# A change to a kernel

A Trainium2 kernel in raw Bass. Each change is traced through the code before it is run; then its result is given, and at the end why.

## The inputs

From the reference program:

~~~python
kernel_name = 'mk_decoder_preln_d2_seqx_r4_5f9f77'
~~~

The reference program's inputs, by name, type and shape:

~~~text
x: float32 [8, 112, 512]
ctx_2048: float32 [8, 375, 512]
mask_BxS2_ik0: int32 [8, 375]
mask_BxS2_bk0: bool [8, 375]
L0_attn_wq: float32 [512, 512]
L0_attn_bq: float32 [512]
L0_attn_wk: float32 [512, 512]
L0_attn_bk: float32 [512]
L0_attn_wv: float32 [512, 512]
L0_attn_bv: float32 [512]
L0_attn_wo: float32 [512, 512]
L0_attn_bo: float32 [512]
L0_xattn_Wq: float32 [512, 512]
L0_xattn_bq: float32 [512]
L0_xattn_Wk: float32 [512, 512]
L0_xattn_bk: float32 [512]
L0_xattn_Wv: float32 [512, 512]
L0_xattn_bv: float32 [512]
L0_xattn_Wo: float32 [512, 512]
L0_xattn_bo: float32 [512]
L0_xattn_ln_gamma: float32 [512]
L0_xattn_ln_beta: float32 [512]
L0_xattn_residual_scale: float32 []
L0_ffn_ln1_w: float32 [512]
L0_ffn_ln2_w: float32 [512]
L0_ffn_Wq: float32 [512, 4096]
L0_ffn_Wk: float32 [512, 512]
L0_ffn_Wv: float32 [512, 512]
L0_ffn_Wo: float32 [4096, 512]
L0_ffn_Wr: float32 [512, 32]
L0_ffn_expert_bias: float32 [32]
L0_ffn_Wg: float32 [32, 512, 256]
L0_ffn_Wu: float32 [32, 512, 256]
L0_ffn_Wd: float32 [32, 256, 512]
L0_ffn_Wsg: float32 [512, 256]
L0_ffn_Wsu: float32 [512, 256]
L0_ffn_Wsd: float32 [256, 512]
L1_attn_Wq: float32 [512, 512]
L1_attn_Wk: float32 [512, 512]
L1_attn_Wv: float32 [512, 512]
L1_attn_Wo: float32 [512, 512]
L1_attn_learnable_bias: float32 [32, 256]
L1_attn_softmax_offset: float32 [32]
L1_xattn_norm_w: float32 [512]
L1_xattn_wq: float32 [512, 512]
L1_xattn_wk: float32 [512, 512]
L1_xattn_wv: float32 [512, 512]
L1_xattn_wo: float32 [512, 512]
L1_xattn_wg: float32 [512, 512]
L1_ffn_w_gate: float32 [2048, 512]
L1_ffn_w_up: float32 [2048, 512]
L1_ffn_w_down: float32 [512, 2048]
~~~

## The kernel

This version passes the check below. Parts that the changes do not touch are left out, as marked.

~~~python
import math
from collections import namedtuple
from contextlib import ExitStack, contextmanager
import numpy as np
import concourse.bass as bass
from concourse import mybir
F32 = mybir.dt.float32
F32R = mybir.dt.float32r
BF16 = mybir.dt.bfloat16
I32 = mybir.dt.int32
U8 = mybir.dt.uint8
ALU = mybir.AluOpType
# ... lines 13 to 15 left out
B, S, D = 8, 112, 512
# ... lines 17 to 27 left out
E_MOE, TOPK, EI = 32, 8, 256
NC = EI // P
# ... lines 30 to 38 left out
RING = 5
# ... lines 40 to 47 left out
EW = 2 * KC * EI + NC * D
# ... lines 49 to 51 left out
PW = EW // NP_
# ... lines 53 to 117 left out
class Norm:
# ... lines 119 to 148 left out
    def roots(self, pool, b):
# ... lines 150 to 153 left out
        if self.kind == "ln_rms":
            pool.wait_ge(self.rstd_done, b + 1)
            pool.tensor_tensor(ssq, rstd, rstd, ALU.mult).then_inc(self.ssq_done, 1)
            pool.wait_ge(self.ssq_done, 2 * b + 1)
            pool.tensor_tensor(ssq, ssq, self.mv[:, b, 1:2], ALU.mult).then_inc(self.ssq_done, 1)
# ... lines 159 to 162 left out
    def rows(self, dve, b):
        dve.wait_ge(self.rstd_done, b + 1)
        dve.tensor_scalar(self.h[:, b, :], self.src[:, b, :], self.mv[:, b, 0:1], self.rstd[:, b:b + 1],
                          ALU.subtract, ALU.mult).then_inc(self.h_done, 1)
        if self.kind == "ln_rms":
            dve.wait_ge(self.rrms_done, b + 1)
            dve.wait_ge(self.h_done, b + 1)
            dve.scalar_tensor_tensor(self.y[:, b, :], self.h[:, b, :], self.rrms[:, b:b + 1], self.w,
                                     ALU.mult, ALU.mult).then_inc(self.y_done, 1)
# ... lines 172 to 197 left out
    def vector(self, dve):
# ... lines 199 to 226 left out
        for b in range(NT):
            dve.tensor_scalar(h[:, b, :], src[:, b, :], mv[:, b, 0:1], rstd[:, b:b + 1],
                              ALU.subtract, ALU.mult).then_inc(self.h_done, 1)
# ... lines 230 to 274 left out
def project(nc, g, norm, name, w_dram, M, out, weights, bias=None, scale=None, rope=None, value=None, also=None,
            early=None, meanwhile=None, parts=None, spill=None, needs=None,
            halve=None, attend=None):
    with ExitStack() as ctx:
        def sb(n, shape, dt=F32):
            return ctx.enter_context(nc.sbuf_tensor(f"{name}_{n}", shape, dt))
# ... lines 281 to 399 left out
        def _(pool):
# ... lines 401 to 412 left out
            def body(i, last):
# ... lines 414 to 417 left out
                for u in range(2):
                    if not last:
                        split_low(i + 1, u)
                    for t in range(NH if rope else 0):
                        r = 2 * u + t
                        pool.wait_ge(swap_done, 8 * i + 2 * r + 2)
                        pool.tensor_tensor(tokens(turned[:, r, :]), tokens(turned[:, r, :]), table(rope[1]),
                                           ALU.mult).then_inc(sin_done, 1)
# ... lines 426 to 437 left out
        def _(dve):
# ... lines 439 to 442 left out
            def body(i, last):
                for u in range(2):
                    for t in range(NH):
# ... lines 446 to 450 left out
                        if rope:
# ... lines 452 to 455 left out
                            dve.tensor_tensor(tokens(cosd[:, r, :]), tokens(bank_of(i, r)[:, 0:HT]), table(rope[0]),
                                              ALU.mult).then_inc(cos_done, 1)
                        elif bias is not None:
                            dve.tensor_scalar(dst, bank_of(i, r)[:, 0:HT], bias[:, 2 * i + u:2 * i + u + 1], scale or 1.0,
                                              ALU.add, ALU.mult).then_inc(out_done, 1)
                        else:
                            dve.tensor_scalar(dst, bank_of(i, r)[:, 0:HT], scale or 1.0, None,
                                              ALU.mult).then_inc(out_done, 1)
# ... lines 464 to 523 left out
def self_attention(nc, g, block, sem, v_lo_done, out_done, all_out, halves_done, name, low, x, qT, kT, v, v_parts, heads, scale,
                   bias, wo_dram, tables_dram, v_bias=None, wo_bias=None, sink=None, bias_in=None, halves=None, q_even=None,
                   following=None):
    SG = heads // 16
# ... lines 528 to 533 left out
    def sb(n, shape, dt=F32):
        made = nc.alloc_sbuf_tensor_at(f"{name}_{n}", shape, dt, offset=at[0])
        at[0] = (at[0] + 4 * math.prod(shape[1:]) + 31) // 32 * 32
        return made
# ... lines 538 to 640 left out
    def _(dve):
        def scale_bias_max(n, j):
# ... lines 643 to 645 left out
            dve.scalar_tensor_tensor(s_rows[:, n % 2, j, :, 0:S],
                                     ps_s[j][0:S, 0:4 * S].rearrange("p (h s) -> p h s", h=4), scale,
                                     bias(n % SG, j), ALU.mult, ALU.add).then_inc(sr_done, 1)
# ... lines 649 to 655 left out
        def heads_out(b):
# ... lines 657 to 660 left out
            for to, at in ring_parts(b):
                o = dve.tensor_tensor(oT[:, :, to], by_head(ps_o[:, 0:KC * S])[:, :, at], r_T[:, :, at], ALU.mult)
# ... lines 663 to 702 left out
        for n in range(N):
# ... lines 704 to 706 left out
            ends = n % SG == SG - 1
            if ends:
                few_inverses(b)
            for j in range(4):
                if n + 2 < N:
                    scale_bias_max(n + 2, j)
                if ends and j == 0:
                    heads_out(b)
            if ends and b:
# ... lines 716 to 816 left out
def cross_attention(nc, g, name, x, qT, ctx_dram, context, w_hi, w_lo, wo_dram, kind, k_bias=None, v_bias=None,
# ... lines 818 to 821 left out
    with ExitStack() as ctx:
        def sb(n, shape, dt=F32):
            return ctx.enter_context(nc.sbuf_tensor(f"{name}_{n}", shape, dt))
# ... lines 825 to 858 left out
        assert nc.sbuf_base <= (ROWS_AT if clip else GATE_AT - 4 * EW), (name, nc.sbuf_base, ROWS_AT if clip else GATE_AT - 4 * EW)
# ... lines 860 to 947 left out
        def _(dve):
            def keys_values(b, m):
# ... lines 950 to 963 left out
                else:
                    dve.tensor_scalar(v[:, b % 2, c, :], ps_kv[n % 2][0:CW, :], mask_cols[:, b * CK + c:b * CK + c + 1],
                                      None, ALU.mult).then_inc(kv_done, 1)
# ... lines 967 to 995 left out
            def heads_out(b):
# ... lines 997 to 1006 left out
                for to, at in ring_parts(b):
                    o = dve.tensor_tensor(oT[:, :, to], by_head(ps_o[:, 0:KC * S])[:, :, at], r_T[:, :, at], ALU.mult)
                o.then_inc(oT_done, 1)
            def rows_of(b):
                dve.wait_ge(y_done, b + 1)
                if clip:
                    dve.scalar_tensor_tensor(y_rows[:, :], ps_y[:, :], norm.rs, norm.bo_rs,
                                             ALU.mult, ALU.add).then_inc(rows_done, 1)
                else:
                    dve.tensor_tensor(y_rows[:, :], ps_y[:, :], gate[:, b, :], ALU.mult).then_inc(rows_done, 1)
            def add(b):
                dve.wait_ge(rows_done, b + 1)
                if clip:
# ... lines 1020 to 1024 left out
                    dve.scalar_tensor_tensor(scaled[:, :], y_rows[:, :], mv[:, 0:1], norm.gamma,
                                             ALU.subtract, ALU.mult).then_inc(sc_done, 1)
                else:
                    dve.tensor_tensor(x[:, b, :], x[:, b, :], y_rows[:, :], ALU.add).then_inc(add_done, 1)
            def finish(b):
                if clip:
# ... lines 1031 to 1033 left out
                    dve.scalar_tensor_tensor(x[:, b, :], scaled[:, :], rstd[:, 0:1], x[:, b, :], ALU.mult, ALU.add
# ... lines 1035 to 1289 left out
def group_attention(nc, g, name, x2, q, kT, v_parts, weights, wq_dram, wo_dram, rope, causal, refill):
# ... lines 1291 to 1297 left out
    with ExitStack() as ctx:
        def sb(n, shape, dt=F32):
            return ctx.enter_context(nc.sbuf_tensor(f"{name}_{n}", shape, dt))
# ... lines 1301 to 1390 left out
        def _(pool):
# ... lines 1392 to 1397 left out
            def sine(i):
# ... lines 1399 to 1401 left out
                pool.tensor_tensor(tokens(turned[:, i % 2, :]), tokens(turned[:, i % 2, :]), table(rope[1]),
                                   ALU.mult).then_inc(sin_done, 1)
# ... lines 1404 to 1407 left out
            def probabilities(n, u):
                pool.wait_ge(r_done, 2 * n + u + 1)
                pool.tensor_tensor(p_at(n, u), p_at(n, u), r_den[:, deep(n), u, :].unsqueeze(2).broadcast_to([S, 4, S]),
                                   ALU.mult).then_inc(pn_done, 1)
# ... lines 1412 to 1494 left out
        def _(dve):
            def cosine(i):
# ... lines 1497 to 1502 left out
                dve.tensor_tensor(tokens(q[:, m, t * HT:(t + 1) * HT]), tokens(ps_q[i % 2][:, 0:HT]), table(rope[0]),
                                  ALU.mult).then_inc(cos_done, 1)
# ... lines 1505 to 1517 left out
            def scale_mask_max(n, u):
# ... lines 1519 to 1521 left out
                dve.scalar_tensor_tensor(p_at(n, u), heads(score_bank(n, u)[0:S]), scale, causal, ALU.mult,
# ... lines 1523 to 1640 left out
                    if k == NT - 1 and h % 2 and h < GQ - 1:
                        y.then_inc(wo_free, 1)
                if to_head == GQ:
                    y.then_inc(y_done, 1)
            for i in range(GQ + 1):
                query(i)
            scores(0)
            for i in range(GQ + 1, LEAD):
                query(i)
            for n in range(N):
                if n < DEEP:
                    for u in range(2):
                        turn(n, u)
                query(unit_a(n))
                tiles_now = list(full_at(n))
                if n + 2 >= DEEP:
                    tiles_now = [(grp, k, at, at + GQ // 2) for grp, k, _, _ in tiles_now for at in (0, GQ // 2)]
                    out_rows(*tiles_now.pop(0))
                for m in softmax_in(n):
                    scores(m)
                if n + 1 >= DEEP:
                    values(n)
                for now in tiles_now:
                    out_rows(*now)
                if n + 1 < DEEP:
                    values(n)
                elif n + 1 < N:
                    for u in range(2):
                        turn(n + 1, u)
                query(unit_b(n))
            out_rows(NG - 1, NT - 1, 0, GQ)
def moe(nc, g, name, x, x_back, x2, w, wr_dram, bias, consts_dram, w_dram, rows_dram, sums_dram):
    with ExitStack() as ctx:
        def sb(n, shape, dt=F32):
            return ctx.enter_context(nc.sbuf_tensor(f"{name}_{n}", shape, dt))
        sem = ctx.enter_context(semaphores(nc, name))
        front_at = (nc.sbuf_base + 31) // 32 * 32
        scT = sb("scT", [E_MOE, T])
        score = sb("score", [P, NT, E_MOE])
        biased = sb("biased", [P, NT, E_MOE])
        replaced = sb("replaced", [P, NT, E_MOE])
        part = sb("part", [P, NT, E_MOE])
        key = sb("key", [P, NT, E_MOE])
        sb("spare_words", [P, 32])
        after_scores = (nc.sbuf_base + 31) // 32 * 32
        mc = sb("consts", [P, NMCONST])
        wr = sb("wr", [P, KC, E_MOE])
        largest = sb("largest", [P, NT, TOPK])
        assert NMCONST + KC * E_MOE + NT * TOPK >= HR
        assert 4 * (T + 5 * NT * E_MOE + 32) >= 4 * (2 * KC * P + 2 * D)
        bT = nc.alloc_sbuf_tensor_at(f"{name}_bT", [P, 2, KC, P], F32, offset=front_at)
        yb = nc.alloc_sbuf_tensor_at(f"{name}_yb", [P, 2, D], F32, offset=front_at + 4 * 2 * KC * P)
        y = sb("y", [P, NT, D])
        hT = sb("hT", [P, KC, T])
        shared = sb("shared", [P, EW])
        ring = sb("ring", [P, (RING + 1) * EW])
        mv = sb("mv", [P, NT, 2])
        ms = sb("ms", [P, NT])
        rrms = sb("rrms", [P, NT])
        total = sb("total", [P, NT])
        r_total = sb("r_total", [P, NT])
        chosen = sb("chosen", [P, NT, E_MOE], BF16)
        before = sb("before", [P, P], BF16)
        steps = sb("steps", [E_MOE, 2 * E_MOE], BF16)
        ones = sb("ones16", [P, P], BF16)
        over = sb("over", [E_MOE, T // HP])
        nb = sb("nb", [E_MOE, 1])
        nb16 = sb("nb16", [E_MOE, P], BF16)
        first = sb("first", [P, E_MOE])
        place = sb("place", [P, NT, TOPK])
        blk = sb("blk", [P, NT, TOPK])
        row = sb("row", [P, NT, TOPK])
        ended = sb("ended", [E_MOE, 1])
        past = sb("past", [E_MOE, NHC], BF16)
        etab = sb("etab", [1, NHC], I32)
        used = sb("used", [E_MOE, 1])
        used16 = sb("used16", [E_MOE, 2], BF16)
        rank = sb("rank", [E_MOE, 1])
        ranked = sb("ranked", [E_MOE, E_MOE], BF16)
        id16 = sb("id16", [E_MOE, 2], BF16)
# ... lines 1721 to 1727 stand in the diff
        one_row = sb("one_row", [P, 4, TOPK, P], F32R)
        one_blk = sb("one_blk", [P, 4, TOPK, NBC], F32R)
        assert 4 * TOPK * (P + NBC) >= 2 * EW
        upper = nc.alloc_sbuf_tensor_at(f"{name}_upper", [P, 2, EW], F32, offset=upper_at)
        spare = sb("spare", [P, NBC])
        idx = sb("idx", [P, NBC], I32)
        upper_idx = sb("upper_idx", [HP, NBC], I32)
        rows = [sb(f"slot_rows{i}", [P, HR]) for i in range(NR - 1)]
        rows.append(nc.alloc_sbuf_tensor_at(f"{name}_slot_rows{NR - 1}", [P, HR], F32, offset=after_scores))
        zero = rows[2][:, :]
        silu = sb("silu", [P, 2, EI])
        prod = sb("prod", [P, 2, EI])
        aT = sb("aT", [P, 2, NC, P])
        ps_n, ps_r = g.bank[0:4], g.bank[4:6]
        ps_gu, ps_a, ps_d, ps_t = g.bank[0:2], g.bank[2], g.bank[3:5], g.bank[5:7]
        ps_c, ps_l = g.bank[5], g.bank[7]
        ps_pos = ps_c[:, 0:NT * E_MOE].rearrange("p (b e) -> p b e", b=NT)
        ps_cnt = ps_c[0:E_MOE, 256:258]
        ps_start = ps_c[:, 260:260 + 2 * E_MOE]
        ps_end = ps_c[0:E_MOE, 328:330]
        ps_etab = ps_c[0:E_MOE, 332:332 + NHC]
        ps_rank = ps_c[0:E_MOE, 332 + NHC:334 + NHC]
        ps_rtab = g.bank[6][0:2, 0:NHC]
        ps_order = g.bank[6][0:2, 160:160 + E_MOE]
        ps_ends = g.bank[6][0:2, 192:192 + E_MOE]
        ps_used = g.bank[6][0:2, 224:224 + E_MOE]
        halves = (slice(0, HP), slice(HP, P))
        def mconst(n):
            return mc[:, MCONSTS[n][0]:MCONSTS[n][0] + MCONSTS[n][1]]
        LOADS = (NT + 1) // 2
        (consts_in, wr_in, shared_in, ring_in, rows_set, tail_set, share_set, sums_set) = map(sem, (
            "consts_in", "wr_in", "shared_in", "ring_in", "rows_set", "tail_set", "share_set", "sums_set"))
        early_in = [sem(f"early_in{h}") for h in range(LOADS)]
        late_in = [sem(f"late_in{h}") for h in range(LOADS)]
        rows_in = [sem(f"rows_in{i}") for i in range(NR)]
        summed = [sem(f"summed{i}") for i in range(4)]
        odd_in, odd_first, odd_done = map(sem, ("odd_in", "odd_first", "odd"))
        (zero_set, c16_done, aggr_done, sq_done, ms_done, rrms_done, y_done, tr_done, hT_done, x_done) = map(sem, (
            "zero", "c16", "aggr", "sq", "ms", "rrms", "y", "tr", "hT", "x"))
        (sc_done, scT_done, sct_done, sig_done, step, pos_done, nb_step, start_done, key_step, etab_done,
         or_done, list_done, idx_done) = map(sem, (
             "sc", "scT", "sct", "sig", "step", "pos", "nb_step", "start", "key_step", "etab", "or",
             "list", "idx"))
        (gu_done, silu_done, prod_done, at_done, aT_done, dn_done, add_done) = map(sem, (
            "gu", "silu", "prod", "at", "aT", "dn", "add"))
        (bt_done, bT_done, yb_done, upper_done) = map(sem, ("bt", "bT", "yb", "upper"))
        (tab_step, rank_mm, tab_mm, tabs_done, ob_done, row_done, first_sum, total_sum) = map(sem, (
            "tab_step", "rank_mm", "tab_mm", "tabs", "ob", "row", "first_sum", "total_sum"))
        block = ctx.enter_context(nc.Block())
        STEP_MASK = 2 * NT + 2
        STEP_SHARE = 2 * NT + 6
        def sums_of(n):
            return n % 2 if n < NBLK - TAIL else 0
        def pairs_in(at, n):
            return sum(sums_of(m) == at for m in range(n))
        def load_even(e, i, into, arrived):
            e.wait_ge(summed[i], 16 * pairs_in(0, NBLK))
            for h in range(LOADS):
                to = min(2 * h + 2, NT)
                e.dma_start(into[:, 2 * h:to, :],
                            sums_dram[i][2 * h * P:to * P, :].rearrange("(b s) d -> s b d", s=P)
                            ).then_inc(arrived[h], 16)
        def unit_of(b):
            return b if b < FRONT else NBLK + b
        def added_by(u):
            return min(u + 1, FRONT) + max(u - FRONT - NBLK + 1, 0)
        @block.sync
        def _(sp):
            sp.dma_start(wr[:, :, :], wr_dram).then_inc(wr_in, 16)
            sp.dma_start(mc[:, :], consts_dram).then_inc(consts_in, 16)
            sp.dma_start(shared[:, :], w_dram[E_MOE]).then_inc(shared_in, 16)
            sp.wait_ge(zero_set, 1)
            sp.dma_start(rows_dram[T:TROWS, :], zero).then_inc(tail_set, 16)
            for i in range(4):
                sp.dma_start(sums_dram[i].rearrange("(a p) d -> p a d", p=P),
                             zero[:, 0:D].unsqueeze(1).broadcast_to([P, TROWS // P, D])).then_inc(sums_set, 16)
            for b in range(NT):
                sp.wait_ge(y_done, b + 1)
                sp.dma_start(rows_dram[tile(b), 0:D], y[:, b, :]).then_inc(rows_set, 16)
            sp.wait_ge(step, STEP_SHARE)
            sp.dma_start(rows_dram[0:T, D:HR].rearrange("(b s) e -> s b e", b=NT), score[:, :, :]).then_inc(share_set, 16)
            sp.wait_ge(tabs_done, 4)
            for r in range(E_MOE):
                if r >= RING:
                    last = sp.value_load(ends[0:1, r - RING:r - RING + 1], min_val=0, max_val=NBLK)
                expert = sp.value_load(order[0:1, r:r + 1], min_val=0, max_val=E_MOE - 1)
                at = sp.value_load(slots_at[0:1, r:r + 1], min_val=0, max_val=RING * EW)
                if r:
                    sp.wait_ge(ring_in, 16 * r)
                if r >= RING:
                    sp.wait_ge(dn_done, last + FRONT)
                sp.dma_start(ring[:, bass.ds(at, EW)], w_dram[bass.ds(expert, 1)].squeeze(0)).then_inc(ring_in, 16)
# ... lines 1820 to 1860 left out
        def _(act):
# ... lines 1862 to 1901 left out
            def upper_slot(n):
                rank = act.value_load(rtab[0:1, 2 * n + 1:2 * n + 2], min_val=0, max_val=E_MOE - 1)
                slot = act.snap(rank % RING * EW)
# ... lines 1905 to 1912 left out
            def copy_upper_down(n, slot):
                if n >= 2:
                    act.wait_ge(dn_done, FRONT + n - 1)
                act.activation(upper[:, n % 2, 2 * KC * EI:EW], ring[:, bass.ds(slot + 2 * KC * EI, NC * D)],
# ... lines 1917 to 1923 left out
            act.wait_ge(tabs_done, 4)
# ... lines 1925 to 1952 left out
        def _(dve):
            def prod_shared(b):
                u = unit_of(b)
                dve.wait_ge(silu_done, u + 1)
                if u >= 2:
                    dve.wait_ge(at_done, u - 1)
                dve.tensor_tensor(prod[:, u % 2, :], ps_gu[u % 2][:, EI:2 * EI], silu[:, u % 2, :],
                                  ALU.mult).then_inc(prod_done, 1)
            def add_shared(b):
                u = unit_of(b)
                dve.wait_ge(dn_done, u + 1)
                dve.wait_ge(x_done, b + 1)
                if b >= FRONT:
                    dve.wait_ge(odd_done, b + 1)
                dve.tensor_tensor(x[:, b, :], ps_d[u % 2][:, :], x[:, b, :], ALU.add).then_inc(add_done, 1)
            def rows_of(b):
                if b >= 4:
                    dve.wait_ge(list_done, b - 3)
                dve.tensor_tensor(one_blk[:, b % 4], mconst("count")[:, 0:NBC].unsqueeze(1).broadcast_to([P, TOPK, NBC]),
                                  blk[:, b, :].unsqueeze(2).broadcast_to([P, TOPK, NBC]), ALU.is_equal).then_inc(ob_done, 1)
                dve.tensor_tensor(one_row[:, b % 4], mconst("count")[:, 0:P].unsqueeze(1).broadcast_to([P, TOPK, P]),
                                  row[:, b, :].unsqueeze(2).broadcast_to([P, TOPK, P]), ALU.is_equal).then_inc(row_done, 1)
            def choose():
                dve.wait_ge(sig_done, 1)
                dve.tensor_tensor(biased[:, :, :], score[:, :, :], bias.unsqueeze(1).broadcast_to([P, NT, E_MOE]),
                                  ALU.add).then_inc(step, 1)
                dve.wait_ge(step, 1)
                for b in range(NT):
                    dve.max(largest[:, b, :], biased[:, b, :]).then_inc(step, 1)
                for b in range(NT):
                    dve.wait_ge(step, 2 + b)
                    dve.match_replace(replaced[:, b, :], largest[:, b, :], biased[:, b, :], NEG).then_inc(step, 1)
                dve.wait_ge(step, 1 + 2 * NT)
                dve.tensor_tensor(chosen[:, :, :], biased[:, :, :], replaced[:, :, :], ALU.not_equal).then_inc(step, 1)
                dve.wait_ge(step, STEP_MASK)
                dve.tensor_tensor(part[:, :, :], chosen[:, :, :], score[:, :, :], ALU.mult).then_inc(step, 1)
                dve.wait_ge(step, STEP_MASK + 1)
                dve.tensor_reduce(total[:, :], part[:, :, :], AX_X, ALU.add).then_inc(step, 1)
                dve.wait_ge(step, STEP_MASK + 2)
                dve.reciprocal(r_total[:, :], total[:, :]).then_inc(step, 1)
                dve.wait_ge(step, STEP_MASK + 3)
                dve.tensor_tensor(score[:, :, :], part[:, :, :], r_total[:, :].unsqueeze(2).broadcast_to([P, NT, E_MOE]),
                                  ALU.mult).then_inc(step, 1)
            def count_blocks():
                dve.wait_ge(pos_done, 1)
                dve.tensor_copy(nb[:, :], ps_cnt[:, 0:1]).then_inc(nb_step, 1)
                dve.wait_ge(nb_step, 1)
                dve.tensor_scalar(over[:, :], mconst("halves")[0:E_MOE], nb[:, 0:1], None, ALU.is_lt).then_inc(nb_step, 1)
                dve.wait_ge(nb_step, 2)
                dve.tensor_reduce(nb[:, :], over[:, :], AX_X, ALU.add).then_inc(nb_step, 1)
                dve.wait_ge(nb_step, 3)
                dve.tensor_copy(nb16[:, :], nb[:, :].broadcast_to([E_MOE, P])).then_inc(nb_step, 1)
                dve.tensor_scalar(used[:, :], nb[:, :], 0.5, None, ALU.is_gt).then_inc(tab_step, 1)
                dve.tensor_scalar(used16[:, :], nb[:, :].broadcast_to([E_MOE, 2]), 0.5, None, ALU.is_gt).then_inc(tab_step, 1)
            def places():
                dve.wait_ge(start_done, 1)
                dve.tensor_scalar(first[:, :], ps_start[:, 0:E_MOE], float(HP), 1.0, ALU.mult, ALU.add).then_inc(key_step, 1)
                dve.tensor_copy(ended[:, :], ps_end[:, 0:1]).then_inc(nb_step, 1)
                dve.tensor_copy(ended16[:, :], ps_end[:, 0:2]).then_inc(tab_step, 1)
                dve.tensor_copy(rank[:, :], ps_rank[:, 0:1]).then_inc(tab_step, 1)
                dve.wait_ge(key_step, 1)
                dve.tensor_tensor(key[:, :, :], ps_pos, first[:, :].unsqueeze(1).broadcast_to([P, NT, E_MOE]),
                                  ALU.add).then_inc(key_step, 1)
                dve.wait_ge(nb_step, 5)
                dve.tensor_scalar(past[:, :], mconst("count")[0:E_MOE, 0:NHC], ended[:, 0:1], None,
                                  ALU.is_ge).then_inc(nb_step, 1)
                dve.wait_ge(tab_step, 4)
                dve.tensor_scalar(ranked[:, :], mconst("count")[0:E_MOE, 0:E_MOE], rank[:, 0:1], used[:, 0:1],
                                  ALU.is_equal, ALU.mult).then_inc(tab_step, 1)
                dve.wait_ge(key_step, 2)
                dve.tensor_tensor(key[:, :, :], key[:, :, :], chosen[:, :, :], ALU.mult).then_inc(key_step, 1)
                dve.wait_ge(key_step, 3)
                for b in range(NT):
                    dve.max(place[:, b, :], key[:, b, :]).then_inc(key_step, 1)
                dve.wait_ge(key_step, 3 + NT)
                dve.tensor_scalar(place[:, :, :], place[:, :, :], 1.0, None, ALU.subtract).then_inc(key_step, 1)
                dve.wait_ge(key_step, 4 + NT)
                dve.tensor_scalar(blk[:, :, :], place[:, :, :], 1.0 / P, 0.498, ALU.mult, ALU.subtract).then_inc(key_step, 1)
                dve.wait_ge(key_step, 5 + NT)
                dve.tensor_scalar(blk[:, :, :], blk[:, :, :], 12582912.0, 12582912.0, ALU.add, ALU.subtract
                                  ).then_inc(key_step, 1)
                dve.wait_ge(key_step, 6 + NT)
                dve.scalar_tensor_tensor(row[:, :, :], blk[:, :, :], -float(P), place[:, :, :], ALU.mult, ALU.add
                                         ).then_inc(key_step, 1)
# ... lines 2037 to 2047 stand in the diff
            def indices():
                dve.wait_ge(list_done, NT)
                dve.tensor_scalar(spare[:, :], ps_l[:, 0:NBC], 0.0, mconst("spare"), ALU.is_equal, ALU.mult
                                  ).then_inc(idx_done, 1)
                dve.wait_ge(idx_done, 1)
                dve.scalar_tensor_tensor(idx[:, :], ps_l[:, 0:NBC], -1.0, spare[:, :], ALU.add, ALU.add
                                         ).then_inc(idx_done, 1)
                dve.scalar_tensor_tensor(upper_idx[:, :], ps_l[HP:P, 0:NBC], -1.0, spare[HP:P, :], ALU.add, ALU.add
                                         ).then_inc(idx_done, 1)
            for b in range(NT):
                dve.bn_aggr(mv[:, b, :], g.stats[:, b, :]).then_inc(aggr_done, 1)
            dve.wait_ge(aggr_done, NT)
            dve.tensor_tensor(ms[:, :], mv[:, :, 0], mv[:, :, 0], ALU.mult).then_inc(sq_done, 1)
            dve.wait_ge(sq_done, 1)
            dve.scalar_tensor_tensor(ms[:, :], ms[:, :], 1e-5, mv[:, :, 1], ALU.add, ALU.add).then_inc(ms_done, 1)
            dve.memset(ones[:, :], 1.0).then_inc(c16_done, 1)
            dve.wait_ge(rrms_done, 1)
            for b in range(NT):
                dve.scalar_tensor_tensor(y[:, b, :], x2[:, b, :], rrms[:, b:b + 1], w, ALU.mult, ALU.mult
                                         ).then_inc(y_done, 1)
            dve.wait_ge(consts_in, 16)
            dve.tensor_copy(before[:, :], mconst("before")).then_inc(c16_done, 1)
            dve.tensor_copy(steps[:, :], mconst("steps")[0:E_MOE]).then_inc(c16_done, 1)
            dve.tensor_copy(id16[:, :], mconst("id")[0:E_MOE]).then_inc(c16_done, 1)
            choose()
            prod_shared(0)
            count_blocks()
            prod_shared(1)
            add_shared(0)
            places()
            prod_shared(2)
            rows_of(0)
            rows_of(1)
            prod_shared(3)
            for b in range(2, NT):
                rows_of(b)
            indices()
            add_shared(1)
            prod_shared(4)
            add_shared(2)
            add_shared(3)
            add_shared(4)
            def prod_block(n):
                u = FRONT + n
                expert = [dve.value_load(etab[0:1, 2 * n + i:2 * n + i + 1], min_val=0, max_val=E_MOE - 1) for i in range(2)]
                dve.wait_ge(silu_done, u + 1)
                dve.wait_ge(at_done, u - 1)
                for i, now in enumerate(halves):
                    p = dve.scalar_tensor_tensor(prod[now, u % 2, :], ps_gu[u % 2][now, EI:2 * EI],
                                                 rows[n % NR][now, bass.ds(expert[i] + D, 1)], silu[now, u % 2, :],
                                                 ALU.mult, ALU.mult)
                p.then_inc(prod_done, 1)
            def collect_y(n):
                dve.wait_ge(dn_done, FRONT + n + 1)
                if n >= 2:
                    at = sums_of(n - 2)
                    dve.wait_ge(summed[2 * at], 16 * pairs_in(at, n - 1))
                    dve.wait_ge(summed[2 * at + 1], 16 * pairs_in(at, n - 1))
                dve.tensor_copy(yb[:, n % 2, :], ps_d[(FRONT + n) % 2][:, :]).then_inc(yb_done, 1)
            def collect_block(n):
                u = FRONT + n
                dve.wait_ge(at_done, u + 1)
                dve.wait_ge(dn_done, u - 1)
                dve.tensor_copy(aT[:, u % 2], ps_a[:, u % 2 * EI:(u % 2 + 1) * EI].rearrange("p (c s) -> p c s", c=NC)
                                ).then_inc(aT_done, 1)
            def add_odd(b):
                dve.wait_ge(odd_in, 32)
                dve.wait_ge(x_done, NT)
                if b < FRONT:
                    dve.wait_ge(add_done, b + 1)
                dve.tensor_tensor(x[:, b, :], x[:, b, :], y[:, b, :], ALU.add).then_inc(odd_first, 1)
                dve.wait_ge(odd_first, b + 1)
                dve.tensor_tensor(x[:, b, :], x[:, b, :], x2[:, b, :], ALU.add).then_inc(odd_done, 1)
            for n in range(NBLK):
                prod_block(n)
                if n:
                    collect_y(n - 1)
                collect_block(n)
                if n >= NBLK - 3:
                    for b in range(3 * (n - NBLK + 3), min(3 * (n - NBLK + 3) + 3, NT)):
# ... lines 2128 to 2149 left out
        def _(pe):
# ... lines 2151 to 2249 left out
            pe.wait_ge(tab_step, 2)
# ... lines 2251 to 2253 left out
            pe.wait_ge(tab_step, 5)
# ... lines 2255 to 2257 left out
            pe.matmul(ps_ends, ended16[:, :], ranked[:, :], start=True, stop=True)
# ... lines 2259 to 2275 left out
            pe.wait_ge(tabs_done, 4)
# ... lines 2277 to 2279 left out
            def slot_of(n):
                rank = pe.value_load(rtab[0:1, 2 * n:2 * n + 1], min_val=0, max_val=E_MOE - 1)
                return pe.snap(rank % RING * EW), pe.snap(rank * 16 + 16)
# ... lines 2283 to 2301 left out
def experts(nc, g, norm, name, w_dram, E, x, a_hi, weights, out):
    U = NH * NC
    early_tiles, late_tiles = range(0, HT // P), range(HT // P, NT)
    with ExitStack() as ctx:
        def sb(n, shape, dt=F32):
            return ctx.enter_context(nc.sbuf_tensor(f"{name}_{n}", shape, dt))
# ... lines 2308 to 2316 left out
        assert nc.sbuf_base <= GATE_AT - 4 * EW
# ... lines 2318 to 2380 left out
        def _(dve):
# ... lines 2382 to 2385 left out
            def unit(e, slot, n):
                t, c = divmod(n, NC)
                dve.wait_ge(silu_done, U * e + n + 1)
                dve.tensor_tensor(prod[:, c, :], ps_u[c][:, 0:HT], silu[:, c, :], ALU.mult).then_inc(prod_done, 1)
# ... lines 2390 to 2478 left out
def program(nc, a, out):
    with ExitStack() as ctx:
        def sb(n, shape, dt=F32):
            return ctx.enter_context(nc.sbuf_tensor(n, shape, dt))
        g = Shared()
        g.bank = [ctx.enter_context(nc.psum_tensor(f"bank{i}", [P, 512], F32)) for i in range(8)]
# ... lines 2485 to 2495 left out
        x_mask = sb("x_mask", [CW, B * CK], I32)
# ... lines 2497 to 2528 left out
        def small_parts(dve):
            dve.memset(g.ones[:, :], 1.0).then_inc(ready, 1)
            dve.wait_ge(loaded, 16 * 4)
            dve.tensor_scalar(x_high[:, :], x_mask[:, :], 0.5, 100.0, ALU.is_gt, ALU.mult).then_inc(ready, 1)
# ... lines 2533 to 2535 left out
            dve.tensor_scalar(bo_rs[:, :], g.row("x_bo"), rs[:, 0:1], None, ALU.mult).then_inc(ready, 1)
# ... lines 2537 to 2545 left out
        def expert_weights(st, name, raw):
            return (raw,
                    st.enter_context(nc.sbuf_tensor(f"{name}_w_hi", [P, 2, EW], F32R)),
                    st.enter_context(nc.sbuf_tensor(f"{name}_w_lo", [P, 2, EW], F32R)))
# ... lines 2550 to 2616 left out
        with ExitStack() as st:
# ... lines 2618 to 2624 left out
            with transposed(nc, g, "b"), value_parts(nc, "b") as v_parts, ExitStack() as w:
# ... lines 2626 to 2628 left out
                def mask_to_bias(dve):
                    dve.wait_ge(y_mask_in, 32)
                    dve.tensor_scalar(y_bias[:, :], y_mask_row[:, :], 1.0, -NEG, ALU.subtract, ALU.mult)
# ... lines 2632 to 2644 left out
        with ExitStack() as st:
# ... lines 2646 to 2658 left out
            z_raw = nc.alloc_sbuf_tensor_at("z_raw", [P, EW], F32, offset=GATE_AT - 4 * EW)
# ... lines 2660 to 2685 left out
def packed(i):
# ... lines 2687 to 2725 left out
    put_m("own", np.tile((np.arange(E_MOE) % RING - RING)[None, :], (P, 1)).astype(np.float32))
# ... lines 2727 to 2778 left out
~~~

## The check

Each version is built for the chip and then run in the instruction-level simulator with its race detector on. The run must end, and the outputs must be finite and agree with the reference within bounds. A version can fail by a data race, a semaphore race, a deadlock, NaN or inf, wrong values, a read of memory that it has not written, or a refusal by the build. The simulator fills memory that was never written with NaN and refuses most reads of bytes that still belong to an earlier tile. The race detector takes semaphore waits and drains, with what follows from them, as order. Queue order serves between TensorE's matmuls and transposes, except in the row-tile case below; on another engine it does not order a compute instruction's write after an earlier compute instruction's read, whatever the distance. It also counts as data races, when nothing orders them, two engines on one PSUM bank and 32-partition quadrant, reads included; two matmuls from different row tiles of one tiling mode into one bank and quadrant; and two Pool instructions in which different Q7 cores both read or both write the same 16 partitions, the cores being counted from each operand's start partition. A wait on an engine's compute instruction covers its earlier compute instructions. Most reads of SBUF or PSUM bytes last written under another tensor's name are refused, padding included.

## Change 1, to the kernel above

~~~diff
--- before.py
+++ after.py
@@ -1721,7 +1721,8 @@
         ended16 = sb("ended16", [E_MOE, 2], BF16)
         rtab = sb("rtab", [1, NHC], I32)
         order = sb("order", [1, E_MOE], I32)
-        ends = sb("ends", [1, E_MOE], I32)
+        ends = sb("ends", [1, E_MOE - RING], I32)
+        lasts = sb("lasts", [1, E_MOE - RING])
         to_slot = sb("to_slot", [1, E_MOE])
         slots_at = sb("slots_at", [1, E_MOE], I32)
         upper_at = (nc.sbuf_base + 31) // 32 * 32
@@ -2037,11 +2038,13 @@
                 dve.wait_ge(tab_mm, 1)
                 dve.tensor_scalar(to_slot[:, :], ps_used[0:1, :], float(EW), None, ALU.mult).then_inc(tab_step, 1)
                 dve.tensor_copy(order[:, :], ps_order[0:1, :]).then_inc(tabs_done, 1)
-                dve.tensor_scalar(ends[:, :], ps_ends[0:1, :], 0.5, 0.25, ALU.mult, ALU.add).then_inc(tabs_done, 1)
                 dve.wait_ge(tab_step, 6)
+                dve.tensor_tensor(lasts[:, :], ps_ends[0:1, 0:E_MOE - RING], to_slot[:, RING:E_MOE], ALU.mult).then_inc(tab_step, 1)
+                dve.wait_ge(tab_step, 7)
                 dve.tensor_tensor(to_slot[:, :], to_slot[:, :], mconst("own")[0:1, :], ALU.mult).then_inc(tab_step, 1)
                 dve.tensor_scalar(rtab[:, :], ps_rtab[0:1, :], float(E_MOE - 1), None, ALU.min).then_inc(tabs_done, 1)
-                dve.wait_ge(tab_step, 7)
+                dve.wait_ge(tab_step, 8)
+                dve.tensor_scalar(ends[:, :], lasts[:, :], 0.5 / EW, 0.25, ALU.mult, ALU.add).then_inc(tabs_done, 1)
                 dve.tensor_scalar(slots_at[:, :], to_slot[:, :], float(RING * EW), None, ALU.add).then_inc(tabs_done, 1)
                 dve.tensor_scalar(etab[:, :], ps_etab[0:1, :], float(E_MOE - 1), None, ALU.min).then_inc(etab_done, 1)
                 dve.wait_ge(key_step, 7 + NT)
~~~

### Trace

1. The diff by hunk.
 - Allocation: `ends` shrinks from [1, 32] to [1, 27] I32, and a new F32 `lasts` [1, 27] is added. What `sb` allocates later in `moe` shifts.
 - Table code: the old `ends` instruction (PSUM bank 6, `tabs_done`) goes. `lasts` = `ps_ends[0:1, 0:27]` × `to_slot[:, 5:32]` is inserted with a `tab_step` increment and a wait for 7. The wait for 7 becomes 8, and `ends` is made from `lasts` with scale `0.5 / EW`, `tabs_done`.

2. Does `tab_step` still count correctly? `count_blocks` gives `used` 1 and `used16` 2. `places` gives `ended16` 3, `rank` 4, `ranked` 5. Then `to_slot` gives 6, `lasts` 7 and the in-place `to_slot` 8. Its DVE waits are 4, 6, 7, 8, each met by the instruction just named; the PE waits are `pe.wait_ge(tab_step, 2)` and `pe.wait_ge(tab_step, 5)`, both below the inserted count.

3. Does `tabs_done` still reach 4 with all tables written? Before: order, ends, rtab, slots_at. After: order 1, rtab 2, ends 3, slots_at 4. The removed increment is replaced one for one. The sp, act and pe queues all wait for 4, which requires all four instructions, so the reordering is harmless.

4. Read-after-write and write-after-read on the small rows. The Trainium skill says a same-engine read after a write on VectorE needs a semaphore. `lasts` reads `to_slot` after `dve.wait_ge(tab_step, 6)`. The in-place write of `to_slot` comes after the wait for 7, so the read by `lasts` has finished. `ends` reads `lasts` behind waits for 7 and 8; `slots_at` reads `to_slot` behind 8. Each pair has its wait.

5. Is the new instruction legal? It takes one PSUM input and one SBUF input, both starting at partition 0, shape [1, 27] on all three operands. The skill allows at most one tensor input from PSUM for a VectorE instruction; `to_slot` lies in SBUF, so that limit holds. The second new form, `tensor_scalar` with two immediates into I32, has the old form with an SBUF source.

6. Bank 6: could PE write there while DVE reads `ps_ends` later than before? The last DVE reads of bank 6 are `lasts` and `rtab`. Both precede `slots_at`, hence precede `tabs_done` 4, where `pe.wait_ge(tabs_done, 4)` stands. The matmuls that produce the tables precede `tab_mm` 1. Some PE lines between are left out; the printed window is still closed at both ends.

7. What value does `ends` hold now? `to_slot` at that point is `ps_used * EW`, with EW = 2·4·256 + 2·512 = 3072, and the use flag of rank r is 0 or 1. For r used, `lasts[r-5]` = end·3072; with NBLK around 72 and 144 half blocks that is at most 442368, exact in fp32. Times 0.5/3072 gives end/2 up to about 1e-7 relative, plus 0.25. End 3 gives 1.75, end 4 gives 2.25, end 144 gives 72.25. Fractions of .25 or .75 stay far from any rounding edge, so the integer equals the old one.

8. For r unused the value is 0.25, so `last` is 0 and the wait falls to `dn_done >= FRONT`. Could that load overwrite live weights? `own` is r % 5 − 5, so `slots_at` for an unused rank is 0·own + 5·EW: the sixth slot of `ring`, `(RING + 1) * EW`. Readers use `rank % RING * EW`, slots 0 to 4. Consecutive loads into the sixth slot are ordered by `sp.wait_ge(ring_in, 16 * r)`. No consumer loses protection.

9. Index range: sp reads `ends[0:1, r - RING]` for r = 5..31, that is 0..26, within 27. First trip r = 5 pairs end 0 with use flag 5; the last, r = 31, pairs end 26 with flag 31. The offset of `to_slot[:, RING:E_MOE]` matches. All 27 words are written before `tabs_done` 4.

10. Placement: growth is about 128 bytes per partition after padding. `upper_at` is recomputed after the new rows, and `upper` still covers only `one_row` and `one_blk`, as the assertion on 2 * EW holds independently of the base. The whole space total cannot be formed from the printed lines.

11. Could a shorter wait form a cycle? It only weakens a wait, so sp proceeds sooner; readers wait on `ring_in` as before.

12. Weighing: no fault found. The riskiest new access is the load for an unused rank without the end wait, closed by the sixth slot in `slots_at`; the remaining doubt is space. The forecast is a pass.

Verdict before the run: it passes the check (chance of passing: 92 in 100).

### Result

The version passed the check. It also gave the right result on a Trainium2 chip.

## Why change 1 passed

A near version failed with a data race:

~~~text
RaceCondition: Single-core race (core 0)
WRITE(m_to_slot) without proper synchronization with prior op READ(m_to_slot) which is DVE instruction #1212, but this WRITE is only synchronized with DVE instructions through #1210.
Prior Instruction I-17614 : DVE TensorTensor wait:S[m_tab_step]>=6 out=[dt.float32@m_lasts_set:[[27, 1], [1, 27]]] in=[dt.float32@bank6_set+192:[[512, 1], [1, 27]], dt.float32@m_to_slot_set+5:[[32, 1], [1, 27]]] op=AluOpType.mult  update:S[m_tab_step]++1
[cut]
~~~

From that version to this one:

~~~diff
--- before.py
+++ after.py
@@ -2041,4 +2041,5 @@
                 dve.wait_ge(tab_step, 6)
                 dve.tensor_tensor(lasts[:, :], ps_ends[0:1, 0:E_MOE - RING], to_slot[:, RING:E_MOE], ALU.mult).then_inc(tab_step, 1)
+                dve.wait_ge(tab_step, 7)
                 dve.tensor_tensor(to_slot[:, :], to_slot[:, :], mconst("own")[0:1, :], ALU.mult).then_inc(tab_step, 1)
                 dve.tensor_scalar(rtab[:, :], ps_rtab[0:1, :], float(E_MOE - 1), None, ALU.min).then_inc(tabs_done, 1)
~~~

The easiest place to break is the in-place rewrite of `to_slot`. The new `lasts` instruction reads `to_slot[:, RING:E_MOE]`, and the next DVE instruction multiplies the whole row by `mconst("own")` into the same bytes. `lasts` increments `tab_step` to 7, and `dve.wait_ge(tab_step, 7)` stands before that rewrite, so the read has finished before the write starts.

The near version lacks exactly that wait. Its message names the pair: the WRITE of `m_to_slot` against the READ by the DVE TensorTensor that writes `m_lasts_set` after waiting for `m_tab_step` >= 6. The reader is #1212, while the writer was ordered only through #1210. The deciding rule comes from the check: on an engine other than TensorE, queue order does not order a compute instruction's write after an earlier compute instruction's read.

The other counts agree. `to_slot` gives 6, `lasts` 7 and the rewrite 8, which is the value awaited before `ends` and `slots_at`. `tabs_done` still has four increments. For an unused rank `ends` becomes 0.25, a block number of 0, but `slots_at` is then `RING * EW`, the sixth slot of `ring`, while readers take `rank % RING * EW`. The early load overwrites no slot they use.

The trace in hindsight. The forecast was right. Step 4 decided it: the rewrite of `to_slot` waits for 7, which `lasts` alone supplies. The page rule cited in step 4 concerns a read after a write; the write after a read is decided by the check's own rule. Step 7's "NBLK around 72" is a guess, since `NBLK` is left out, and the 3072 for `EW` rests on `KC` and `P`, also left out. Step 6 leans on partly unprinted PE lines for `tab_mm`. The pass settles the space doubt of step 10, and the chip run gave the right result.

To carry over. When a new VectorE instruction reads a row that a later one rewrites in place, check that it, or a VectorE compute instruction between it and the rewrite, increments a semaphore and that the rewrite waits for that count, or that an explicit drain stands between them; where an increment was added, check that later counts on that semaphore moved up by one.
